# A change to a kernel

A Trainium2 kernel in Tile. Each change is traced through the code before it is run; then its result is given, and at the end why.

## The inputs

From the reference program:

~~~python
kernel_name = 'mk_metaformer_d4_conv_nchw128_50a030'
~~~

The reference program's inputs, by name, type and shape:

~~~text
x: float32 [4, 128, 64, 64]
L0_conv_w_reduce: float32 [32, 128]
L0_conv_b_reduce: float32 [32]
L0_conv_w_span: float32 [392, 32]
L0_conv_b_span: float32 [392]
L0_ffn_W: float32 [128, 128]
L0_ffn_V: float32 [128, 128]
L0_ffn_gamma: float32 [128]
L0_ffn_beta: float32 [128]
L1_conv_w_off: float32 [18, 128, 3, 3]
L1_conv_b_off: float32 [18]
L1_conv_w_mod: float32 [9, 128, 3, 3]
L1_conv_b_mod: float32 [9]
L1_conv_weight: float32 [128, 128, 3, 3]
L1_conv_bias: float32 [128]
L1_ffn_gate_w: float32 [64, 128]
L1_ffn_gate_b: float32 [64]
L1_ffn_weight1: float32 [64, 129, 512]
L1_ffn_weight2: float32 [64, 513, 128]
L2_conv_reweight: float32 [124, 128, 3, 3]
L2_conv_conv_w: float32 [4, 128, 3, 3]
L2_ffn_gate_w: float32 [64, 128]
L2_ffn_gate_b: float32 [64]
L2_ffn_weight1: float32 [64, 129, 512]
L2_ffn_weight2: float32 [64, 513, 128]
L3_conv_w_qkv: float32 [384, 128]
L3_conv_w_out: float32 [128, 128]
L3_conv_b_out: float32 [128]
L3_ffn_router_w: float32 [128, 8]
L3_ffn_router_b: float32 [8]
L3_ffn_expert_w: float32 [8, 128, 128]
L3_ffn_expert_b: float32 [8, 128]
~~~

## The kernel

This version passes the check below. Parts that the changes do not touch are left out, as marked.

~~~python
from contextlib import ExitStack
from functools import partial
import concourse.bass as bass
import concourse.tile as tile
from concourse import mybir
from concourse.masks import make_identity
from concourse._compat import with_exitstack
F32 = mybir.dt.float32
BF16 = mybir.dt.bfloat16
I32 = mybir.dt.int32
U32 = mybir.dt.uint32
AF = mybir.ActivationFunctionType
ALU = mybir.AluOpType
AX = mybir.AxisListType
PSUM = bass.MemoryType.PSUM
ENG = mybir.EngineType
ORDERED = {ENG.PE, ENG.Activation, ENG.DVE, ENG.Pool}
P = 128
B, H, W = 4, 64, 64
N = H * W
CH = 512
NCH = N // CH
ROWS = CH // W
NT = N // P
class Net:
    def __init__(self, tc, ins, out, const, xs):
# ... lines 27 to 29 left out
        self.ident = const.tile([P, P], F32, name="ident")
        make_identity(nc, self.ident)
        self.cent = const.tile([P, P], F32, name="cent")
        nc.vector.tensor_scalar_add(self.cent, self.ident, -1.0 / P)
        self.ewin = const.tile([P, 63], F32, name="ewin")
        nc.vector.memset(self.ewin, 0.0)
        nc.vector.memset(self.ewin[:, 31:32], 1.0 / P)
        self.eps = {}
        for e in (1e-5, 1e-6):
            t = const.tile([P, 1], F32, name=f"eps{len(self.eps)}")
            nc.vector.memset(t, e)
            self.eps[e] = t
    def row_of_ones(self, n, j):
        return self.ident[0:n, j : j + 1].to_broadcast([n, P])
    def chunk(self, b, c):
        return self.xs[:, b, c * CH : (c + 1) * CH]
    def layernorm(self, batches, eps, dst, sb, ps, banks=2, deep=1):
        self.centred(batches, eps, dst, sb, ps, banks, deep)()
    def centred(self, batches, eps, dst, sb, ps, banks=2, deep=1):
        nc = self.nc
        todo = [(b, c) for b in batches for c in range(NCH)]
        n = len(todo)
        pv = ps.tile([P, CH], F32, name="ln_var", tag="pv", bufs=deep)
        squares = []
        for j, (b, c) in enumerate(todo):
            pd = ps.tile([P, CH], F32, name="ln_d", tag="pd", bufs=banks)
            nc.tensor.matmul(pd, self.cent, self.chunk(b, c), start=True, stop=True)
            d = dst(b, c)
            nc.vector.tensor_copy(d, as_shape(pd, d))
            sq = sb.tile([P, CH], F32, name="ln_sq", tag="ln_sq", bufs=4)
            nc.scalar.activation(sq, pd, AF.Square)
            squares.append(sq)
            if j % 4 == 3:
                r = j // 4
                for q in range(4):
                    nc.tensor.matmul(
                        pv[32 * q : 32 * q + 32],
                        self.ewin[:, 31 - r : 63 - r],
                        squares[j - 3 + q],
                        start=r == 0,
                        stop=j == n - 1,
                    )
        rstd = sb.tile([P, CH], F32, name="ln_rstd", tag="ln_rstd", bufs=deep)
        nc.scalar.activation(rstd, pv, AF.Sqrt, bias=self.eps[eps])
        nc.vector.reciprocal(rstd, rstd)
        def scaled():
            for j, (b, c) in enumerate(todo):
                rows = slice(32 * (j % 4), 32 * (j % 4) + 32)
                own = 32 * (j % 4) + j // 4
                pb = ps.tile([P, CH], F32, name="ln_r", tag="pd", bufs=banks)
                nc.tensor.matmul(
                    pb,
                    self.ident[rows, own : own + 1].to_broadcast([32, P]),
                    rstd[rows],
                    start=True,
                    stop=True,
                )
                d = dst(b, c)
                nc.vector.tensor_mul(d, d, as_shape(pb, d))
        return scaled
    def normed(self, b, eps, dst, sb, bank):
        nc = self.nc
        pv = bank("pv")
        squares = []
        def variances(r):
            for q in range(4):
                nc.tensor.matmul(
                    pv[32 * q : 32 * q + 32],
                    self.ewin[:, 31 - r : 63 - r],
                    squares[4 * r + q],
                    start=r == 0,
                    stop=r == 1,
                )
        for c in range(NCH):
            pd = bank()
            nc.tensor.matmul(pd, self.cent, self.chunk(b, c), start=True, stop=True)
            d = dst(c)
            nc.vector.tensor_copy(d, as_shape(pd, d))
            sq = sb.tile([P, CH], F32, name="ln_sq", tag="ln_sq", bufs=6)
            nc.scalar.activation(as_shape(sq, d), d, AF.Square)
            squares.append(sq)
            if c == 5:
                variances(0)
            yield
        variances(1)
        rstd = sb.tile([P, CH], F32, name="ln_rstd", tag="ln_rstd")
        nc.scalar.activation(rstd, pv, AF.Sqrt, bias=self.eps[eps])
        nc.vector.reciprocal(rstd, rstd)
        yield
        for c in range(NCH):
            rows = slice(32 * (c % 4), 32 * (c % 4) + 32)
            own = 32 * (c % 4) + c // 4
            pb = bank()
            nc.tensor.matmul(
                pb, self.ident[rows, own : own + 1].to_broadcast([32, P]), rstd[rows], start=True, stop=True
            )
            d = dst(c)
            nc.vector.tensor_mul(d, d, as_shape(pb, d))
            if c % 2:
                yield
def as_shape(t, like):
    return t.rearrange("p (r w) -> p r w", w=like.shape[2]) if len(like.shape) == 3 else t
def padded_pair(net, pool, pad, name):
    side = H + 2 * pad
    out = []
    for i in range(2):
        t = pool.tile([P, side, side], F32, name=f"{name}{i}", bufs=1)
        net.nc.gpsimd.memset(t, 0.0)
        out.append(t)
    return out
def involution(net):
    tc, nc, ins = net.tc, net.nc, net.ins
    K, DIL, PAD, CR = 7, 2, 6, 32
    SIDE = H + 2 * PAD
    TAPS, BLOCKS = 4, 4
    UNITS = 2 * K
    BAND = 16
    SEEN = BAND + 2 * PAD
    SPAN = BAND * W
    EXTRA = DIL * (TAPS - 1)
    with ExitStack() as ctx:
        dram = ctx.enter_context(tc.tile_pool(name="inv_dram", bufs=1, space=bass.MemoryType.DRAM))
        image = dram.tile([B, P, SIDE * SIDE + EXTRA], F32, name="inv_image")
        reds = dram.tile([B, P, N], F32, name="inv_reds")
        held = ctx.enter_context(tc.tile_pool(name="inv_in", bufs=2))
        wspan = held.tile([P, UNITS * BLOCKS * TAPS * 2], F32, name="wspan", bufs=1)
        bias = held.tile([P, UNITS, BLOCKS], F32, name="bspan", bufs=1)
        def load(band):
            b, r = divmod(band, H // BAND)
            seen = held.tile([P, BLOCKS, SEEN * SIDE], F32, name="inv_seen", tag="inv_seen")
            red = held.tile([P, SPAN], F32, name="inv_red", tag="inv_red")
            nc.sync.dma_start(red, reds[b, :, r * SPAN : (r + 1) * SPAN])
            for blk in range(BLOCKS):
                for k in range(TAPS):
                    first = r * BAND * SIDE + k * DIL
                    nc.sync.dma_start(
                        seen[k * CR : (k + 1) * CR, blk, :],
                        image[b, blk * CR : (blk + 1) * CR, first : first + SEEN * SIDE],
                    )
            return seen, red
        loaded = []
        with tc.tile_pool(name="inv_a", bufs=2) as sb, tc.tile_pool(name="inv_a_ps", bufs=2, space=PSUM) as ps:
            wred = sb.tile([P, TAPS, CR], F32, name="wred", bufs=1)
            bred = sb.tile([P, 1], F32, name="bred", bufs=1)
            for k in range(TAPS):
                nc.sync.dma_start(wred[:, k, :], ins["L0_conv_w_reduce"])
                nc.sync.dma_start(bred[k * CR : (k + 1) * CR], ins["L0_conv_b_reduce"])
            zero = sb.tile([P, PAD * SIDE + EXTRA], F32, name="inv_zero", bufs=1)
            nc.vector.memset(zero, 0.0)
            for b in range(B):
                nc.sync.dma_start(image[b, :, 0 : PAD * SIDE], zero[:, 0 : PAD * SIDE])
                nc.sync.dma_start(image[b, :, (PAD + H) * SIDE : SIDE * SIDE + EXTRA], zero)
            rows = [
                [sb.tile([P, ROWS, SIDE], F32, name=f"inv_rows{i}_{c}", bufs=1) for c in range(NCH)]
                for i in range(2)
            ]
            for i in range(2):
                for t in rows[i]:
                    nc.gpsimd.memset(t, 0.0)
            for k in range(TAPS):
                nc.sync.dma_start(wspan[k * CR : (k + 1) * CR], ins["L0_conv_w_span"])
            for m in range(TAPS * 2):
                nc.sync.dma_start(
                    bias[m * 16 : (m + 1) * 16].rearrange("p u n -> p (u n)"),
                    ins["L0_conv_b_span"][m : m + 1, :].to_broadcast([16, UNITS * BLOCKS]),
                )
            def inside(b, c):
                return rows[b % 2][c][:, :, PAD : PAD + W]
            second = net.centred([0], 1e-6, inside, sb, ps, 4, 2)
            for b in range(B):
                after = net.centred([b + 1], 1e-6, inside, sb, ps, 4, 2) if b + 1 < B else None
                second()
                second = after
                for c in range(NCH):
                    first = (PAD + c * ROWS) * SIDE
                    nc.sync.dma_start(
                        image[b, :, first : first + ROWS * SIDE],
                        rows[b % 2][c].rearrange("p r x -> p (r x)"),
                    )
                    pr = ps.tile([P, CH], F32, name="inv_pr", tag="pr")
                    nc.tensor.matmul(
                        as_shape(pr, inside(b, c)),
                        wred.rearrange("p k r -> p (k r)"),
                        inside(b, c),
                        start=True,
                        stop=True,
                    )
                    rd = sb.tile([P, CH], F32, name="inv_rd", tag="inv_rd")
                    nc.scalar.activation(rd, pr, AF.Identity, bias=bred)
                    nc.sync.dma_start(reds[b, :, c * CH : (c + 1) * CH], rd)
                if b >= B - 2:
                    loaded.append(load(b - (B - 2)))
        sb = ctx.enter_context(tc.tile_pool(name="inv", bufs=2))
        ps = ctx.enter_context(tc.tile_pool(name="inv_ps", bufs=1, space=PSUM))
        wtap = sb.tile([P, UNITS * BLOCKS * TAPS * 2, 16], F32, name="wtap", bufs=1)
        nc.vector.tensor_copy(wtap, wspan.unsqueeze(2).to_broadcast(list(wtap.shape)))
        wtap = wtap.rearrange("p (u n m) c -> p u n (m c)", u=UNITS, n=BLOCKS)
        fold = sb.tile([P, CR], F32, name="inv_fold", bufs=1)
        nc.vector.tensor_copy(fold, net.ident[:, 0:CR])
        for k in range(1, TAPS):
            nc.vector.tensor_add(fold, fold, net.ident[:, k * CR : (k + 1) * CR])
        def make(unit, seen, red, n):
            i, half = divmod(unit, 2)
            m = P - CR * half
            prods = []
            for blk in (2 * n, 2 * n + 1):
                pk = ps.tile([P, 2, CH], F32, name="inv_pk", tag="pk", bufs=3)
                for h in range(2):
                    rg = slice(CR * (2 * (blk % 2) + h), CR * (2 * (blk % 2) + h) + CR)
                    nc.tensor.matmul(
                        pk[0:m, h, :],
# ... lines 241 to 244 left out
                    )
                view = seen[0:m, blk].rearrange("p (r x) -> p r x", x=SIDE)[
                    :, i * DIL : i * DIL + BAND, half * TAPS * DIL : half * TAPS * DIL + W
                ]
                prod = sb.tile([P, 2, CH], F32, name="inv_prod", tag="inv_prod", bufs=8)
                of = prod[0:m].rearrange("p h (r x) -> p (h r) x", x=W)
                by = bias[0:m, unit, blk : blk + 1]
                if blk == 1:
                    nc.scalar.activation(prod[0:m], pk[0:m], AF.Identity, bias=by)
                    nc.gpsimd.tensor_mul(of, view, of)
                else:
                    nc.vector.scalar_tensor_tensor(
                        out=of,
# ... lines 258 to 262 left out
                    )
                prods.append(prod)
            return prods
        def add(unit, po, prods, h):
            m = P - CR * (unit % 2)
            for blk, prod in enumerate(prods):
                nc.tensor.matmul(
                    po[CR * blk : CR * (blk + 1), h, :],
                    fold[0:m],
                    prod[0:m, h, :],
                    start=unit == 0,
                    stop=unit == UNITS - 1,
                )
        with tc.manual_schedule(engines=ORDERED):
            before = None
            for band in range(B * H // BAND):
                b, r = divmod(band, H // BAND)
                seen, red = loaded.pop(0)
                po = ps.tile([P, 2, CH], F32, name="inv_out", tag="out")
                for unit in range(UNITS):
# ... lines 283 to 296 left out
def recurrence(net):
    tc, nc, ins = net.tc, net.nc, net.ins
    LEN, WARM, MOST, BLK = 32, 20, 1.05, 2
    SEGS = N // LEN
    PAIR = B // 2
    PART = CH // LEN
    with (
        tc.tile_pool(name="rnn", bufs=1) as sb,
        tc.tile_pool(name="rnn_y", bufs=3) as yp,
        tc.tile_pool(name="rnn_ps", bufs=2, space=PSUM) as ps,
    ):
        w = sb.tile([P, P], F32, name="rnn_w")
        nc.sync.dma_start(w, ins["L0_ffn_W"])
        wt = sb.tile([P, P], F32, name="rnn_wt")
        nc.sync.dma_start(wt, ins["L0_ffn_Wt"])
        vt = sb.tile([P, P], F32, name="rnn_vt")
        nc.sync.dma_start(vt, ins["L0_ffn_Vt"])
        gb = sb.tile([P, 2], F32, name="rnn_gb")
        nc.sync.dma_start(gb[:, 0:1], ins["L0_ffn_gamma"])
        nc.sync.dma_start(gb[:, 1:2], ins["L0_ffn_beta"])
        xn = sb.tile([P, LEN, B, SEGS], F32, name="rnn_xn")
        ends = [sb.tile([P, PAIR, SEGS + 1], F32, name=f"rnn_ends{g}") for g in range(2)]
        for e in ends:
            nc.gpsimd.memset(e, 0.0)
        stats = sb.tile([P, LEN, nc.vector.BN_STATS_DIM], F32, name="rnn_stats")
        mv = sb.tile([P, nc.vector.BN_AGGR_DIM], F32, name="rnn_mv")
        scale = sb.tile([P, 1], F32, name="rnn_scale")
        shift = sb.tile([P, 1], F32, name="rnn_shift")
        norm = sb.tile([P, 1], F32, name="rnn_norm")
        beyond = sb.tile([1, 2], F32, name="rnn_beyond")
        flag = sb.tile([1, 1], I32, name="rnn_flag")
        def bank(tag="pd"):
            return ps.tile([P, CH], F32, name=f"rnn_{tag}", tag=tag, bufs={"pd": 3, "pv": 1}[tag])
        def statistics(t):
            pw = bank()
            nc.tensor.matmul(pw, wt, xn[:, t].rearrange("p b s -> p (b s)"), start=True, stop=True)
            nc.vector.bn_stats(stats[:, t, :], pw)
        with tc.manual_schedule(engines=ORDERED):
# ... lines 335 to 371 left out
        def inputs(t, g):
            py = ps.tile([P, BLK, PAIR, SEGS], F32, name=f"rnn_py{g}", tag=f"py{g}", bufs=2)
            nc.tensor.matmul(
                py, wt, xn[:, t : t + BLK, g * PAIR : (g + 1) * PAIR, :], start=True, stop=True
            )
            return py
        def sweep(first, add, starts):
            last = list(starts)
            py = [inputs(first, g) for g in range(2)]
            for t0 in range(first, LEN, BLK):
                ys = [
                    yp.tile([P, BLK, PAIR, SEGS], F32, name=f"rnn_y{g}", tag=f"y{g}") for g in range(2)
# ... lines 384 to 401 left out
        def begin():
            return [e[:, :, 0:SEGS] for e in ends]
        with tc.manual_schedule(engines=ORDERED):
# ... lines 405 to 408 left out
        with tc.manual_schedule(engines=ORDERED):
            sweep(0, True, begin())
def deformable(net):
    tc, nc, ins = net.tc, net.nc, net.ins
    KK, PAD = 9, 1
    SIDE = H + 2
    NO = 3 * KK
    Q4 = 4
    BANKS = {"pt": 3, "out": 2, "pd": 1, "pv": 1}
    GATHERED = 16
    with ExitStack() as ctx:
        dram = ctx.enter_context(tc.tile_pool(name="dcn_dram", bufs=1, space=bass.MemoryType.DRAM))
        tables = [dram.tile([SIDE, SIDE, 4, P], F32, name=f"dcn_table{b}") for b in range(B)]
        one = ctx.enter_context(tc.tile_pool(name="dcn", bufs=1))
        sb = ctx.enter_context(tc.tile_pool(name="dcn_s", bufs=2))
        ps = ctx.enter_context(tc.tile_pool(name="dcn_ps", bufs=2, space=PSUM))
        woff = one.tile([P, KK, 32], F32, name="dcn_woff")
# ... lines 426 to 428 left out
        boff = one.tile([P, 1], F32, name="dcn_boff")
# ... lines 430 to 433 left out
        wk = one.tile([P, KK, P], F32, name="dcn_wk")
        nc.sync.dma_start(wk, ins["L1_conv_weight"])
        bias = one.tile([P, 1], F32, name="dcn_bias")
        nc.sync.dma_start(bias, ins["L1_conv_bias"])
        zero = one.tile([SIDE, P], F32, name="dcn_zero")
        nc.vector.memset(zero, 0.0)
        grids = []
        for axis in range(2):
            grid = one.tile([P, NT, KK], I32, name=f"dcn_grid{axis}")
# ... lines 443 to 449 left out
            t = one.tile([P, NT, KK], F32, name=f"dcn_at{axis}")
# ... lines 451 to 453 left out
        def new(name, dtype=F32):
            kept = 2 if name == "idx" or name[0] == "w" else 1
            return sb.tile([P, NT, KK], dtype, name=f"dcn_{name}", tag=f"dcn_{name}", bufs=kept)
        made = {}
        def plan(b):
            xp = pads[b % 2]
            def bank(tag="pd" if b else "pt"):
                return ps.tile([P, CH], F32, name=f"dcn_{tag}", tag=tag, bufs=BANKS[tag])
            def inside(c):
                return xp[:, PAD + c * ROWS : PAD + (c + 1) * ROWS, PAD : PAD + W]
            for q in range(4):
# ... lines 465 to 470 left out
            squares = []
            def variances(r):
                for q in range(4):
                    nc.tensor.matmul(
                        pv[32 * q : 32 * q + 32],
                        net.ewin[:, 31 - r : 63 - r],
                        squares[4 * r + q],
                        start=r == 0,
                        stop=r == 1,
                    )
            for c in range(NCH):
# ... lines 482 to 489 left out
                sq = sb.tile([P, CH], F32, name="ln_sq", tag="ln_sq", bufs=4)
# ... lines 491 to 495 left out
            rstd = sb.tile([P, CH], F32, name="ln_rstd", tag="ln_rstd", bufs=1)
# ... lines 497 to 513 left out
            for c2 in range(NCH // 2):
                xt = sb.tile([W, 2 * ROWS, P], F32, name="dcn_xt", tag="dcn_xt")
# ... lines 516 to 530 left out
            off = sb.tile([P, NT, NO], F32, name="dcn_off", tag="dcn_off", bufs=1)
            for c4 in range(NCH // Q4):
# ... lines 533 to 546 left out
                om = sb.tile([P, CH], F32, name="dcn_om", tag="dcn_om", bufs=1)
# ... lines 548 to 598 left out
        def taken(m, two):
            rows, idx, wq, j, k = m
            gs = []
            for i in two:
                g = sb.tile([P, 4 * P], F32, name="dcn_g", tag="g", bufs=GATHERED)
# ... lines 604 to 610 left out
            def weight(q, i):
                return wq[q][:, j + i, k : k + 1]
            ones, sums = [], []
            for i, g in zip(two, gs):
                s = sb.tile([P, P], F32, name="dcn_one", tag="one", bufs=10)
# ... lines 616 to 624 left out
            for i, g in zip(two, gs):
                s = sb.tile([P, P], F32, name="dcn_sum", tag="sum", bufs=10)
# ... lines 627 to 636 left out
        def joined(pt, two, ones, sums):
            for i, one_, s in zip(two, ones, sums):
                out = pt[:, i * P : (i + 1) * P]
                nc.tensor.matmul(out, one_, net.ident, start=i == 0, stop=False)
                nc.tensor.matmul(out, s, net.ident, start=False, stop=i == 3)
        parts = ps.tile([P, 2, P], F32, name="dcn_part", bufs=1)
        with tc.manual_schedule(engines=ORDERED):
# ... lines 644 to 648 left out
            def at(lag, do, *args):
                later.setdefault(n + lag, []).append(partial(do, *args))
            def turn_back(k, pt, po, b, c):
                st = sb.tile([P, CH], F32, name="dcn_st", tag="st")
                nc.scalar.copy(st, pt)
                at(2, convolve, k, st, po, b, c)
            def convolve(k, st, po, b, c):
                nc.tensor.matmul(po, wk[:, k, :], st, start=k == 0, stop=k == KK - 1)
                if k == KK - 1:
                    at(2, finish, b, c, po)
            def finish(b, c, po):
                xo = net.chunk(b, c)
                nc.vector.scalar_tensor_tensor(out=xo, in0=po, scalar=bias, in1=xo, op0=ALU.add, op1=ALU.add)
            def step():
                nonlocal n
                n += 1
                for do in later.pop(n, ()):
                    do()
                next(side, None)
            for b in range(B):
# ... lines 669 to 672 left out
                for c in range(NCH):
                    po = ps.tile([P, CH], F32, name="dcn_out", tag="out", bufs=BANKS["out"])
                    for k in range(KK):
                        pt = ps.tile([P, CH], F32, name="dcn_pt", tag="pt", bufs=BANKS["pt"])
# ... lines 677 to 684 left out
def expert_choice(net, layer):
    tc, nc, ins = net.tc, net.nc, net.ins
    E, D, HID = 64, P, 512
    NH = HID // P
    EG = 4
    GROUPS = E // EG
    CG = P // EG
    PAIRS = B // 2
    EARLY, LATE = 3, 2
    GONE = -3.0e38
    w1, w2 = ins[f"L{layer}_ffn_weight1"], ins[f"L{layer}_ffn_weight2"]
    with ExitStack() as ctx:
        keep = ctx.enter_context(tc.tile_pool(name="moe", bufs=1))
        early = ctx.enter_context(tc.tile_pool(name="moe_w", bufs=EARLY))
        gate = keep.tile([D, E], F32, name="moe_gate")
        nc.sync.dma_start(gate, ins[f"L{layer}_ffn_gate_w"])
        gbias = keep.tile([P, 1], F32, name="moe_gbias")
        b2 = keep.tile([P, D], F32, name="moe_b2")
# ... lines 703 to 705 left out
        b1 = keep.tile([E, HID], F32, name="moe_b1")
        nc.sync.dma_start(b1, w1[:, D, :])
        b1t = keep.tile([P, NH, E], F32, name="moe_b1t")
        pooled = keep.tile([P, E, CG], F32, name="moe_pooled")
        nc.gpsimd.memset(pooled, 0.0)
        acts = [keep.tile([P, NH, EG, CG], F32, name=f"moe_act{i}") for i in range(2)]
        for t in acts:
            nc.gpsimd.memset(t, 0.0)
        FROM = E - EG
        back = keep.tile([P, PAIRS, FROM + P], F32, name="moe_back")
# ... lines 716 to 719 left out
        chosen = [keep.tile([P, N], F32, name=f"moe_chosen{i}") for i in range(PAIRS)]
        totals = [keep.tile([P, 1], F32, name=f"moe_total{i}") for i in range(PAIRS)]
        cgate = keep.tile([D, E], F32, name="moe_cgate")
        def load(g):
            wp = early if g % (EARLY + LATE) < EARLY else late
            e0 = g * EG
            t1 = wp.tile([D, EG, HID], F32, name="moe_w1", tag="w1")
            nc.sync.dma_start(t1, w1[e0 : e0 + EG, 0:D, :].rearrange("e d h -> d e h"))
            t2 = wp.tile([P, EG, NH * D], F32, name="moe_w2", tag="w2")
            nc.sync.dma_start(t2, w2[e0 : e0 + EG, 0:HID, :].rearrange("e (p i) o -> p e (i o)", i=NH))
            return t1, t2
        weights = [load(g) for g in range(EARLY)]
        with (
            tc.tile_pool(name="moe_a", bufs=2) as sb,
            tc.tile_pool(name="moe_a_ps", bufs=3, space=PSUM) as ps,
            tc.manual_schedule(engines=ORDERED),
        ):
            def bank(tag, name):
                return ps.tile([P, CH], F32, name=f"moe_{name}", tag=tag, bufs=3 if tag in "ab" else 1)
            stats = {}
            def stat(p, j):
                if j == 0:
                    stats[p] = (bank("pv", "pv"), [])
                pv, squares = stats[p]
                pd = bank("a", "pd")
                nc.tensor.matmul(pd, net.cent, net.chunk(2 * p + j // NCH, j % NCH), start=True, stop=True)
                sq = sb.tile([P, CH], F32, name="moe_sq", tag="moe_sq", bufs=6)
                nc.scalar.activation(sq, pd, AF.Square)
                squares.append(sq)
                if j % 4 == 1 and j > 4:
                    variances(p, j // 4 - 1)
            def variances(p, r):
                pv, squares = stats[p]
                for q in range(4):
                    nc.tensor.matmul(
                        pv[32 * q : 32 * q + 32],
                        net.ewin[:, 31 - r : 63 - r],
                        squares[4 * r + q],
                        start=r == 0,
                        stop=r == 3,
                    )
            rstds, turned = {}, {}
            def scales(p):
                variances(p, 3)
                rstd = sb.tile([P, CH], F32, name="moe_rstd", tag="moe_rstd")
                nc.scalar.activation(rstd, stats[p][0], AF.Sqrt, bias=net.eps[1e-5])
                rstds[p] = rstd
            def inverted(p):
                nc.vector.reciprocal(rstds[p], rstds[p])
            def turn_scales(p):
                pt = bank("a", "pr")
                for k in range(4):
                    nc.tensor.transpose(pt[:, k * P : (k + 1) * P], rstds[p][:, k * P : (k + 1) * P], net.ident)
                turned[p] = sb.tile([P, 2, NCH, 4], F32, name="moe_turned", tag="moe_turned")
                nc.vector.tensor_copy(
                    turned[p].rearrange("p i (a q) k -> p k q (i a)", q=4),
                    pt.rearrange("p (k q r) -> p k q r", q=4, r=32)[:, :, :, 0:4],
                )
# ... lines 778 to 799 left out
            def largest(p):
                top = sb.tile([P, 8], F32, name="moe_top", tag="moe_top")
                nc.vector.max(out=top, in_=chosen[p])
                neg = sb.tile([P, 1], F32, name="moe_neg", tag="moe_neg")
                nc.vector.tensor_scalar_mul(neg, top[:, 0:1], -1.0)
                tops[p] = (top, neg)
            def exponentials(p):
                exps[p] = sb.tile([P, N], F32, name="moe_exp", tag="moe_exp", bufs=1)
                nc.scalar.activation(exps[p], chosen[p], AF.Exp, bias=tops[p][1], accum_out=totals[p])
            def choose(p):
                lg = chosen[p]
                nc.vector.match_replace(out=lg, in_to_replace=tops[p][0], in_values=lg, imm_value=GONE)
                nc.vector.reciprocal(totals[p], totals[p])
                nc.vector.scalar_tensor_tensor(
                    out=lg, in0=lg, scalar=GONE, in1=exps[p], op0=ALU.is_equal, op1=ALU.mult
                )
                diags[p] = sb.tile([P, P], F32, name="moe_diag", tag="moe_diag")
                nc.vector.tensor_scalar_mul(diags[p], net.ident, totals[p])
            accs = {}
            def pool(p, t, on_scalar):
# ... lines 820 to 826 left out
                tt = sb.tile([P, 3, P], F32, name="moe_tt", tag="moe_tt", bufs=3)
# ... lines 828 to 840 left out
            def gather(p, t, tt):
                for i in range(2):
                    half = slice(i * E, (i + 1) * E)
                    nc.tensor.matmul(
                        accs[p][:, half],
                        tt[:, 1 + i, :],
                        tt[:, 0, half],
                        start=t == 0 and i == 0,
                        stop=t == NT - 1 and i == 1,
                    )
            def centre(p):
                raw = sb.tile([P, 2 * E], F32, name="moe_raw", tag="moe_raw")
                nc.scalar.copy(raw, accs[p])
                pc = bank("a", "pc")[:, 0 : 2 * E]
                nc.tensor.matmul(pc, net.cent, raw, start=True, stop=True)
                nc.vector.tensor_copy(
                    pooled[:, :, 2 * p : 2 * p + 2], pc.rearrange("p (i e) -> p e i", e=E)
                )
# ... lines 859 to 905 left out
        ob = ctx.enter_context(tc.tile_pool(name="moe_out", bufs=1))
        ots = [ob.tile([P, D], F32, name=f"moe_ot{i}") for i in range(PAIRS)]
        with (
            tc.tile_pool(name="moe_b", bufs=2) as sb,
            tc.tile_pool(name="moe_b_ps", bufs=2, space=PSUM) as ps,
            tc.tile_pool(name="moe_w_b", bufs=LATE) as late,
            tc.manual_schedule(engines=ORDERED),
        ):
            def first(g):
                e0 = g * EG
                t1, t2 = weights.pop(0) if weights else load(g)
                ph = ps.tile([P, HID], F32, name="moe_ph", tag="ph")
                for j in range(EG):
                    nc.tensor.matmul(
                        ph[j * CG : (j + 1) * CG], pooled[:, e0 + j, :], t1[:, j, :], start=True, stop=True
                    )
                hs = sb.tile([P, HID], F32, name="moe_hs", tag="hs")
                nc.scalar.copy(hs, ph)
                return hs, t2
            def turn(g, hs):
                e0 = g * EG
                pt = ps.tile([P, NH, EG, CG], F32, name="moe_pt2", tag="pt2")
                for i in range(NH):
                    nc.tensor.transpose(pt[:, i].rearrange("p j k -> p (j k)"), hs[:, i:HID:NH], net.ident)
                hid = sb.tile([P, NH, EG, B], F32, name="moe_hid", tag="hid")
# ... lines 931 to 938 left out
            def second(g, act, t2):
                po = ps.tile([P, D], F32, name="moe_po", tag="po")
                for i in range(NH):
                    for j in range(EG):
                        nc.tensor.matmul(
                            po[j * CG : (j + 1) * CG],
                            act[:, i, j, :],
                            t2[:, j, i * D : (i + 1) * D],
                            start=i == 0,
                            stop=i == NH - 1,
                        )
                out = sb.tile([P, D], F32, name="moe_outs", tag="outs", bufs=3)
                nc.vector.tensor_copy(out, po)
                return out
            handed = ps.tile([P, PAIRS, D], F32, name="moe_handed", tag="handed", bufs=1)
            def hand(g, out):
                for p in range(PAIRS):
                    nc.tensor.matmul(
                        handed[:, p, :],
                        back[:, p, FROM - EG * g : FROM - EG * g + P],
                        out,
                        start=g == 0 and p == 0,
                        stop=g == GROUPS - 1 and p == PAIRS - 1,
                    )
# ... lines 963 to 975 left out
        with tc.tile_pool(name="moe_c_ps", bufs=8, space=PSUM) as ps:
            for p in range(PAIRS):
                for c in range(NCH):
                    for i in range(2):
                        py = ps.tile([P, CH], F32, name="moe_py", tag="py")
# ... lines 981 to 986 left out
def convolution(net):
    tc, nc, ins = net.tc, net.nc, net.ins
    KK, PAD, CLIPPED = 9, 1, 124
    with tc.tile_pool(name="conv", bufs=2) as sb, tc.tile_pool(name="conv_ps", bufs=2, space=PSUM) as ps:
        wk = sb.tile([P, KK, P], F32, name="conv_w", bufs=1)
# ... lines 992 to 997 left out
        def bank(tag="pd"):
            return ps.tile([P, CH], F32, name=f"conv_{tag}", tag=tag, bufs={"pd": 4, "po": 3, "pv": 1}[tag])
        def clipped(b):
            def inside(c):
                return pads[b % 2][:, PAD + c * ROWS : PAD + (c + 1) * ROWS, PAD : PAD + W]
            for n, _ in enumerate(net.normed(b, 1e-6, inside, sb, bank)):
                if n > NCH:
                    c2 = n - NCH - 1
                    for c in (2 * c2, 2 * c2 + 1):
                        nc.vector.tensor_scalar(inside(c), inside(c), -1.0, 1.0, op0=ALU.max, op1=ALU.min)
                yield
        with tc.manual_schedule(engines=ORDERED):
# ... lines 1010 to 1026 left out
def attention(net):
    tc, nc, ins = net.tc, net.nc, net.ins
    HEADS, DH = 4, 32
    SCALE = DH ** (-0.5)
    QT = CH // P
    NG = B * NCH
    LEAD = 6
    with ExitStack() as ctx:
        dram = ctx.enter_context(tc.tile_pool(name="att_dram", bufs=1, space=bass.MemoryType.DRAM))
        waiting = [dram.tile([P, N], F32, name=f"att_waiting{b}") for b in range(B)]
        one = ctx.enter_context(tc.tile_pool(name="att", bufs=1))
        wo = one.tile([P, P], F32, name="att_wo")
        nc.sync.dma_start(wo, ins["L3_conv_w_out"])
        bo = one.tile([P, 1], F32, name="att_bo")
        nc.sync.dma_start(bo, ins["L3_conv_b_out"])
        ones_b = one.tile([P, P], BF16, name="att_ones_b")
        nc.vector.memset(ones_b, 1.0)
        ones_f = one.tile([P, DH], F32, name="att_ones_f")
        nc.vector.memset(ones_f, 1.0)
        ident_b = one.tile([P, P], BF16, name="att_ident_b")
        nc.vector.tensor_copy(ident_b, net.ident)
        parts = one.tile([P, QT, P], BF16, name="att_parts")
        nc.vector.memset(parts, 0.0)
        cw = one.tile([P, 3 * P], F32, name="att_cw")
        with tc.tile_pool(name="att_w", bufs=1) as wp, tc.tile_pool(name="att_w_ps", bufs=1, space=PSUM) as ps:
            wqkv = wp.tile([P, 3 * P], F32, name="att_wqkv")
            nc.sync.dma_start(wqkv, ins["L3_conv_w_qkv"])
            pw = ps.tile([P, CH], F32, name="att_pw")
            nc.tensor.matmul(pw[:, 0 : 3 * P], net.cent, wqkv, start=True, stop=True)
            nc.vector.tensor_copy(cw, pw[:, 0 : 3 * P])
        sb = ctx.enter_context(tc.tile_pool(name="att_s", bufs=2))
        ps = ctx.enter_context(tc.tile_pool(name="att_ps", bufs=1, space=PSUM))
        def bank(tag, dtype=F32):
            return ps.tile([P, CH], dtype, name=f"att_{tag}", tag=tag, bufs={"sc": 3}.get(tag, 1))
        def banks():
            return ps.tile([P, 2, CH], F32, name="att_mx", tag="mx", bufs=2)
        def new_query():
            return sb.tile([P, CH], F32, name="att_q", tag="att_q", bufs=3)
        def pair():
            return sb.tile([P, 2, CH], F32, name="att_pair", tag="att_pair", bufs=1)
        state = {}
        def project(b):
            ks = sb.tile([P, N], F32, name="att_k", tag="att_k")
            scale = sb.tile([P, CH], F32, name="att_scale", tag="att_scale", bufs=1)
            turned = sb.tile([P, NCH, QT], F32, name="att_turned", tag="att_turned")
# ... lines 1072 to 1136 left out
        def query(b, c):
            q = new_query()
            nc.sync.dma_start(q, waiting[b][:, c * CH : (c + 1) * CH])
            state[b][1][c] = q
        vals = {}
        def values(b, c):
            if c == 0:
                vals[b] = one.tile([P, NT, P], F32, name="att_vals", tag="att_vals")
            pv = bank("sc").rearrange("p (t c) -> p t c", c=P)
            for t in range(QT):
                tok = slice((QT * c + t) * P, (QT * c + t + 1) * P)
                nc.tensor.matmul(pv[:, t, :], net.xs[:, b, tok], cw[:, 2 * P : 3 * P], start=True, stop=True)
            nc.vector.tensor_mul(
                vals[b][:, QT * c : QT * (c + 1), :],
                pv,
                state[b][2][:, c, :].unsqueeze(2).to_broadcast([P, QT, P]),
            )
        lows = {}
        def pass_a(g):
# ... lines 1156 to 1158 left out
            low = sb.tile([P, QT, HEADS], F32, name="att_low", tag="att_low")
            for t in range(QT):
                most = sb.tile([P, HEADS, NCH], F32, name="att_most", tag="att_most")
# ... lines 1162 to 1185 left out
        def finish_a(low, left):
            part = parts.rearrange("p t (h j) -> p t h j", h=HEADS)
            left = left.rearrange("p (t h) -> p t h", h=HEADS)
            nc.vector.tensor_copy(left, low)
            for j in range(3):
                nc.vector.tensor_copy(part[:, :, :, j], left)
                if j < 2:
                    nc.vector.tensor_sub(left, left, part[:, :, :, j])
        def bring(g):
            pt = bank("sc", BF16)
            for t in range(QT):
                nc.tensor.transpose(pt[:, t * P : (t + 1) * P], parts[:, t, :], ident_b)
            rows = sb.tile([P, CH], BF16, name="att_rows", tag="att_rows")
            nc.vector.tensor_copy(rows, pt)
            lows[g] = rows
        def lowered(g, h, upto):
            pe = bank("sc")
            lower(pe, g, h, slice(0, upto))
            return pe
        def lower(pe, g, h, cols):
            r = slice(h * DH, (h + 1) * DH)
            nc.tensor.matmul(pe[:, cols], ones_b[r], lows[g][r, cols], start=cols.start == 0, stop=False)
# ... lines 1208 to 1220 left out
        def add_up(block, t, ex):
            name = "sum" if t % 3 == 1 else "acc"
            if t < 2:
                block[name] = sb.tile([P, HEADS, CH], F32, name=f"att_{name}", tag=f"att_{name}", bufs=2)
                if t == 1:
                    nc.sync.dma_start(block["sum"], ex)
                else:
                    nc.gpsimd.tensor_copy(block["acc"], ex)
            elif t % 3 == 1:
                nc.gpsimd.dma_start(block["sum"], ex, accum_op=ALU.add)
            else:
                nc.gpsimd.tensor_add(block["acc"], block["acc"], ex)
        def join(block):
            nc.gpsimd.dma_start(block["sum"], block["acc"], accum_op=ALU.add)
        def take(block):
            block["hidden"] = sb.tile([P, CH], F32, name="att_hidden", tag="att_hidden", bufs=1)
            nc.scalar.copy(block["hidden"], block["pv"])
        def total(block):
            po = bank("sc")
            for h in range(HEADS):
                nc.tensor.matmul(
                    po[h * DH : (h + 1) * DH], ones_f, block["sum"][:, h, :], start=True, stop=True
                )
            block["inv"] = sb.tile([P, CH], F32, name="att_inv", tag="att_inv", bufs=1)
            nc.vector.tensor_copy(block["inv"], po)
        def invert(block, i):
            part = block["inv"][:, i * P : (i + 1) * P]
            nc.vector.reciprocal(part, part)
        def scale(block):
            nc.gpsimd.tensor_mul(block["hidden"], block["hidden"], block["inv"])
        def project_out(block, g):
            po = bank("sc")
            for h in range(HEADS):
                r = slice(h * DH, (h + 1) * DH)
                nc.tensor.matmul(po[r], wo[:, r], block["hidden"], start=True, stop=True)
            xo = net.chunk(*divmod(g, NCH))
            nc.vector.scalar_tensor_tensor(out=xo, in0=po, scalar=bo, in1=xo, op0=ALU.add, op1=ALU.add)
        with tc.manual_schedule(engines=ORDERED):
# ... lines 1259 to 1270 left out
            def at(slot, do, *args):
                queue.setdefault(slot, []).append(partial(do, *args))
            first = lowered(0, 2, CH // 2)
            before = None
            for g in range(NG):
# ... lines 1276 to 1280 left out
                for t in range(NT):
                    slot = g * NT + t
                    ex = sb.tile([P, HEADS, CH], F32, name="att_ex", tag="att_ex", bufs=5)
# ... lines 1284 to 1335 left out
def top2_experts(net):
    tc, nc, ins = net.tc, net.nc, net.ins
    E, Q4 = 8, 4
    QUADS = B * NCH // Q4
    with ExitStack() as ctx:
        one = ctx.enter_context(tc.tile_pool(name="top2", bufs=1))
        sb = ctx.enter_context(tc.tile_pool(name="top2_s", bufs=2))
        ps = ctx.enter_context(tc.tile_pool(name="top2_ps", bufs=2, space=PSUM))
        wr = one.tile([P, 32], F32, name="top2_wr")
        nc.sync.dma_start(wr, ins["L3_ffn_router_w"])
        br = one.tile([P, 1, E], F32, name="top2_br")
        nc.sync.dma_start(br[:, 0, :], ins["L3_ffn_router_b"].to_broadcast([P, E]))
        be = one.tile([P, Q4, P], F32, name="top2_be")
        nc.sync.dma_start(be, ins["L3_ffn_expert_b"].rearrange("r (q c) -> r q c", c=P))
        we = one.tile([P, E, P], F32, name="top2_we")
        nc.sync.dma_start(we, ins["L3_ffn_expert_w"].rearrange("e d c -> d e c"))
        number = one.tile([P, 16, E], I32, name="top2_number")
        nc.gpsimd.iota(number, pattern=[[0, 16], [1, E]], base=-E, channel_multiplier=0)
        rank = one.tile([P, 16, E], F32, name="top2_rank")
        nc.vector.tensor_scalar_mul(rank, number, -1.0)
        gates = []
        for i in range(2):
            t = one.tile([P, Q4, P], F32, name=f"top2_gates{i}")
            nc.vector.memset(t, 0.0)
            gates.append(t)
        def bank(tag):
            return ps.tile([P, CH], F32, name=f"top2_{tag}", tag=tag, bufs={"pw": 4}.get(tag, 2))
        def small(name, last=1):
            shape = [P, 16, last] if last > 1 else [P, 16]
            return sb.tile(shape, F32, name=f"top2_{name}", tag=f"top2_{name}")
        def of_token(t):
            return t.unsqueeze(2).to_broadcast([P, 16, E])
        def first_best(lg, name):
            most = small(f"most{name}")
            nc.vector.tensor_reduce(most, lg, AX.X, ALU.max)
            hit = small(f"hit{name}", E)
            nc.vector.tensor_tensor(hit, lg, of_token(most), ALU.is_equal)
            nc.vector.tensor_mul(hit, hit, rank)
            place = small(f"place{name}")
            nc.vector.tensor_reduce(place, hit, AX.X, ALU.max)
            nc.vector.tensor_tensor(hit, rank, of_token(place), ALU.is_equal)
            return most, hit
        def choose(pt, g):
            v = pt.rearrange("p (k q c) -> p k q c", k=Q4, q=Q4)
            rstd = sb.tile([P, Q4, Q4], F32, name="top2_rstd", tag="top2_rstd")
# ... lines 1381 to 1411 left out
        def prepare(quad):
            b, r = divmod(quad, NCH // Q4)
            d = sb.tile([P, Q4, CH], F32, name="top2_d", tag="top2_d")
            squares = []
            for q in range(Q4):
# ... lines 1417 to 1419 left out
                sq = sb.tile([P, CH], F32, name="top2_sq", tag="top2_sq", bufs=4)
# ... lines 1421 to 1430 left out
            lt = sb.tile([P, CH], F32, name="top2_lt", tag="top2_lt")
# ... lines 1432 to 1443 left out
            gt = sb.tile([P, CH], F32, name="top2_gt", tag="top2_gt")
# ... lines 1445 to 1447 left out
        def gated(quad, q, i):
# ... lines 1449 to 1458 left out
            for j in range(4):
                xg = sb.tile([P, CH], F32, name="top2_xg", tag="top2_xg", bufs=9)
# ... lines 1461 to 1464 left out
        with tc.manual_schedule(engines=ORDERED):
# ... lines 1466 to 1484 left out
PHASES = (
# ... lines 1486 to 1495 left out
def metaformer(ctx, tc, ins, out):
    nc = tc.nc
    const = ctx.enter_context(tc.tile_pool(name="const", bufs=1))
    xs = const.tile([P, B, N], F32, name="xs")
    for b in range(B):
        nc.sync.dma_start(xs[:, b, :], ins["x"][b])
    net = Net(tc, ins, out, const, xs)
    for phase in PHASES:
        phase(net)
# ... lines 1505 to 1507 left out
    def column(v):
        return v.reshape(-1, 1)
    def taps(v):
        return v.reshape(v.shape[0], v.shape[1], 9).transpose(1, 2, 0)
# ... lines 1512 to 1536 left out
    bias = np.zeros((4, 4, 4, 2, 4, P), np.float32)
# ... lines 1538 to 1541 left out
def kernel(**inputs):
# ... lines 1543 to 1546 left out
    for name, v in laid_out(inputs).items():
        arrays[f"in_{name}"] = v
        ins[name] = nc.dram_tensor(
            f"in_{name}", v.shape, mybir.dt.from_np(v.dtype), kind="ExternalInput"
        ).ap()
    out = nc.dram_tensor("out", (B, P, N), F32, kind="ExternalOutput").ap()
# ... lines 1553 to 1557 left out
~~~

## The check

Each version is built for the chip and then run in the instruction-level simulator with its race detector on. The run must end, and the outputs must be finite and agree with the reference within bounds. A version can fail by a data race, a semaphore race, a deadlock, NaN or inf, wrong values, a read of memory that it has not written, or a refusal by the build. The simulator fills memory that was never written with NaN and refuses most reads of bytes that still belong to an earlier tile. Tile gives a tile its slot at its first write; tiles of one tag take their slots in the order in which the code first writes them, while other ready work may be reordered; a deadlock over slots is found when the kernel is built.

## Change 1, to the kernel above

~~~diff
--- before.py
+++ after.py
@@ -127,6 +127,62 @@
             nc.vector.tensor_mul(d, d, as_shape(pb, d))
             if c % 2:
                 yield
+    def normed_groups(self, n, eps, sb, bank, scaled, by_scalar, ahead=2):
+        nc = self.nc
+        PN = n * NCH
+        ds, rstds = {}, {}
+        def stat(p, j, pv, squares):
+            pd = bank()
+            nc.tensor.matmul(pd, self.cent, self.chunk(n * p + j // NCH, j % NCH), start=True, stop=True)
+            d = sb.tile([P, CH], F32, name="ln_d", tag="ln_d", bufs=PN + ahead)
+            if by_scalar[p]:
+                nc.scalar.copy(d, pd)
+            else:
+                nc.vector.tensor_copy(d, pd)
+            sq = sb.tile([P, CH], F32, name="ln_sq", tag="ln_sq", bufs=6)
+            nc.scalar.activation(sq, pd, AF.Square)
+            squares.append(sq)
+            ds[p, j] = d
+        def variances(r, pv, squares):
+            for q in range(4):
+                nc.tensor.matmul(
+                    pv[32 * q : 32 * q + 32],
+                    self.ewin[:, 31 - r : 63 - r],
+                    squares[4 * r + q],
+                    start=r == 0,
+                    stop=r == PN // 4 - 1,
+                )
+        def scale(p, r):
+            pbs = []
+            for q in range(4):
+                rows = slice(32 * q, 32 * q + 32)
+                own = 32 * q + r
+                pb = bank("pb")
+                nc.tensor.matmul(
+                    pb, self.ident[rows, own : own + 1].to_broadcast([32, P]), rstds[p][rows], start=True, stop=True
+                )
+                pbs.append(pb)
+            for q, pb in enumerate(pbs):
+                j = 4 * r + q
+                scaled(n * p + j // NCH, j % NCH, ds.pop((p, j)), pb)
+        for p in range(B // n):
+            pv, squares = bank("pv"), []
+            for j in range(PN):
+                stat(p, j, pv, squares)
+                if j % 4 == 1 and j > 4:
+                    variances(j // 4 - 1, pv, squares)
+                if p and j % 4 == 3 and j > 4:
+                    scale(p - 1, j // 4 - 1)
+            variances(PN // 4 - 1, pv, squares)
+            rstd = sb.tile([P, CH], F32, name="ln_rstd", tag="ln_rstd", bufs=2)
+            nc.scalar.activation(rstd, pv, AF.Sqrt, bias=self.eps[eps])
+            nc.vector.reciprocal(rstd, rstd)
+            rstds[p] = rstd
+        scale(B // n - 2, PN // 4 - 1)
+        yield
+        for r in range(PN // 4):
+            scale(B // n - 1, r)
+            yield
 def as_shape(t, like):
     return t.rearrange("p (r w) -> p r w", w=like.shape[2]) if len(like.shape) == 3 else t
 def padded_pair(net, pool, pad, name):
@@ -179,13 +235,9 @@
             for b in range(B):
                 nc.sync.dma_start(image[b, :, 0 : PAD * SIDE], zero[:, 0 : PAD * SIDE])
                 nc.sync.dma_start(image[b, :, (PAD + H) * SIDE : SIDE * SIDE + EXTRA], zero)
-            rows = [
-                [sb.tile([P, ROWS, SIDE], F32, name=f"inv_rows{i}_{c}", bufs=1) for c in range(NCH)]
-                for i in range(2)
-            ]
-            for i in range(2):
-                for t in rows[i]:
-                    nc.gpsimd.memset(t, 0.0)
+            rows = [sb.tile([P, ROWS, SIDE], F32, name=f"inv_rows{i}", bufs=1) for i in range(8)]
+            for t in rows:
+                nc.gpsimd.memset(t, 0.0)
             for k in range(TAPS):
                 nc.sync.dma_start(wspan[k * CR : (k + 1) * CR], ins["L0_conv_w_span"])
             for m in range(TAPS * 2):
@@ -193,32 +245,27 @@
                     bias[m * 16 : (m + 1) * 16].rearrange("p u n -> p (u n)"),
                     ins["L0_conv_b_span"][m : m + 1, :].to_broadcast([16, UNITS * BLOCKS]),
                 )
-            def inside(b, c):
-                return rows[b % 2][c][:, :, PAD : PAD + W]
-            second = net.centred([0], 1e-6, inside, sb, ps, 4, 2)
-            for b in range(B):
-                after = net.centred([b + 1], 1e-6, inside, sb, ps, 4, 2) if b + 1 < B else None
-                second()
-                second = after
-                for c in range(NCH):
-                    first = (PAD + c * ROWS) * SIDE
-                    nc.sync.dma_start(
-                        image[b, :, first : first + ROWS * SIDE],
-                        rows[b % 2][c].rearrange("p r x -> p (r x)"),
-                    )
-                    pr = ps.tile([P, CH], F32, name="inv_pr", tag="pr")
-                    nc.tensor.matmul(
-                        as_shape(pr, inside(b, c)),
-                        wred.rearrange("p k r -> p (k r)"),
-                        inside(b, c),
-                        start=True,
-                        stop=True,
-                    )
-                    rd = sb.tile([P, CH], F32, name="inv_rd", tag="inv_rd")
-                    nc.scalar.activation(rd, pr, AF.Identity, bias=bred)
-                    nc.sync.dma_start(reds[b, :, c * CH : (c + 1) * CH], rd)
-                if b >= B - 2:
-                    loaded.append(load(b - (B - 2)))
+            def bank(tag="pd"):
+                return ps.tile([P, CH], F32, name=f"inv_{tag}", tag=tag, bufs={"pd": 2, "pv": 1, "pb": 4, "pr": 1}[tag])
+            def scaled(b, c, d, pb):
+                row = rows[(b * NCH + c) % len(rows)]
+                inside = row[:, :, PAD : PAD + W]
+                nc.vector.tensor_mul(inside, as_shape(d, inside), as_shape(pb, inside))
+                first = (PAD + c * ROWS) * SIDE
+                nc.sync.dma_start(
+                    image[b, :, first : first + ROWS * SIDE], row.rearrange("p r x -> p (r x)")
+                )
+                pr = bank("pr")
+                nc.tensor.matmul(
+                    as_shape(pr, inside), wred.rearrange("p k r -> p (k r)"), inside, start=True, stop=True
+                )
+                rd = sb.tile([P, CH], F32, name="inv_rd", tag="inv_rd", bufs=3)
+                nc.scalar.activation(rd, pr, AF.Identity, bias=bred)
+                nc.sync.dma_start(reds[b, :, c * CH : (c + 1) * CH], rd)
+            with tc.manual_schedule(engines=ORDERED):
+                for n, _ in enumerate(net.normed_groups(1, 1e-6, sb, bank, scaled, (False, True, False, True), 4)):
+                    if n == 0:
+                        loaded += [load(0), load(1)]
         sb = ctx.enter_context(tc.tile_pool(name="inv", bufs=2))
         ps = ctx.enter_context(tc.tile_pool(name="inv_ps", bufs=1, space=PSUM))
         wtap = sb.tile([P, UNITS * BLOCKS * TAPS * 2, 16], F32, name="wtap", bufs=1)
~~~

### Trace

1. Hunks in order.
 - Hunk 1 adds `normed_groups`. It uses SBUF tags `ln_d` (bufs `PN + ahead`), `ln_sq` (6) and `ln_rstd` (2), and banks `pd`, `pv`, `pb`.
 - Hunk 2 replaces the 16 `inv_rows` tiles with 8, still zeroed on gpsimd.
 - Hunk 3 replaces the `centred` loop with `bank`, `scaled` and a `manual_schedule(engines=ORDERED)` loop over `normed_groups(1, 1e-6, sb, bank, scaled, ..., 4)`. `inv_rd` goes to 3 bufs, and the loads of bands 0 and 1 happen at the first yield.

2. PSUM. Each `[P, CH]` F32 tile is 2048 bytes, one bank. The tags give pd 2 + pv 1 + pb 4 + pr 1 = 8 banks. The Trainium skill (PSUM) gives 8 per partition. It fits exactly.

3. Operand legality.
 - `nc.scalar.copy(d, pd)` and the Square read PSUM on ScalarE, which is legal.
 - `tensor_mul(inside, d, pb)` has one PSUM input, which VectorE allows. Both its SBUF start and its output start are at partition 0.
 - The pr matmul takes `wred` as [128, 128] and `inside` as 8 x 64 = 512 columns, one bank.
 - The variance matmuls write 32 partitions each, with `start=r == 0` per quadrant. Each quadrant's bits are cleared separately, so four open groups are safe.

4. Is the rotation of the eight row tiles sound? `(b * 8 + c) % 8 = c`, so batch b+1 chunk c reuses the tile of batch b chunk c. The multiply writes only columns 6 to 69, so the zero borders stay. Tile tracks the earlier DMA read as a WAR dependency. This closes on the tracked tile `row`.

5. SBUF space during `inv_a`, in bytes per partition. Const holds:
 - `xs` 4 x 4096 x 4 = 65536
 - `ident` 512, `cent` 512, `ewin` 252, two eps 8
 - sum 66820

6. Pool `inv_in` is open at the same time:
 - `wspan` 14 x 4 x 4 x 2 x 4 = 1792
 - `bspan` 14 x 4 x 4 = 224
 - `inv_seen` 4 x 28 x 76 x 4 = 34048, two bufs 68096
 - `inv_red` 1024 x 4 = 4096, two bufs 8192
 - sum 78304, running total 145124

7. Pool `inv_a` after the change:
 - `wred` 512, `bred` 4
 - `inv_zero` (6 x 76 + 6) x 4 = 1848
 - rows 8 x (8 x 76 x 4 = 2432) = 19456
 - `ln_d` 12 x 2048 = 24576
 - `ln_sq` 6 x 2048 = 12288
 - `ln_rstd` 2 x 2048 = 4096
 - `inv_rd` 3 x 2048 = 6144
 - sum 68924, total 145124 + 68924 = 214048

8. The Trainium skill (SBUF) gives 224 KiB active less 16 KiB of DMA-descriptor scratch, 208 KiB, which is 212992 bytes. The new total is 1056 bytes above, before any padding. Does the passing version fit by the same count? Its rows took 16 x 2432 = 38912, it had no `ln_d`, `ln_sq` was 4 x 2048 = 8192 and `inv_rd` 4096. The change is -19456 + 24576 + 4096 + 2048 = +11264, so it stood at 202784 and fitted.

9. Is 212992 plausible as the real limit? The attention phase serves as a test.
 - Const is 66820.
 - `att` is 512 + 4 + 256 + 128 + 256 + 1024 + 1536 + 16384 = 20100.
 - `att_s` printed tags are q 6144, pair 4096, k 32768, scale 2048, turned 256, low 128, most 256, rows 2048, sum and acc 32768, hidden 2048, inv 2048, ex 40960, which is 125568.
 - The sum is 212488, 504 bytes below 212992.
 The passing kernel is therefore consistent with that limit. It does not show that no larger one is configured, since part of `kernel` is left out. Tags hidden in `project` and `pass_a` could also add to this figure.

10. Could some of those tiles not coexist? `held` is entered before `inv_a`, and `load` allocates from it inside the `inv_a` block (`loaded += [load(0), load(1)]`). Both its bufs belong to the pool throughout. `inv_a` closes only after the loop, and const is open for the whole kernel. Nothing overlaps.

11. The loop of `normed_groups` with n = 1: PN = 8, four groups.
 - `if p and j % 4 == 3 and j > 4` holds only at j = 7, giving `scale(p - 1, 0)`.
 - After the loop comes `scale(2, 1)`, then `scale(3, 0)` and `scale(3, 1)`.
 - `scale(0, 1)` and `scale(1, 1)` are never called. For n = 2 the pattern would be complete: r = 0, 1, 2 inside and 3 after.
 - So `image` and `reds` for batches 0 and 1, chunks 4 to 7, are never written, although the involution loads them. That is a second fault, reached only in simulation.

12. `ln_d` slots, 12 in number.
 - p = 0 writes 8 tiles. Those with j = 4 to 7 have no reader and free themselves after the copy. p = 1 therefore still finds four slots, and p = 2 finds room too.
 - At p = 3 all eight tiles of p = 2 await `scale(2, 0)` and `scale(2, 1)`. Tiles (3,0) to (3,3) take the last four slots.
 - The ScalarE copy into (3,4) needs a slot freed by the VectorE multiply of `scale(2, 0)`. Its pb matmul stands on PE after the stat matmul of (3,7).
 - That matmul needs a `pd` bank freed by the copy of (3,5), which is behind (3,4) on ScalarE. With PE and Activation in `ORDERED` this is a cycle, a third fault.

13. Ranking. The space overflow follows from pool sizes alone, which are fixed once the tiles are traced; the slot cycle appears only when instructions are scheduled, and the unwritten DRAM only when run. The forecast is a build refusal for lack of SBUF space, by a margin of 1056 bytes. If the true limit is slightly larger, the slot deadlock of step 12 would come first instead. Passing would need all three findings to be wrong.

Verdict before the run: the build refuses it (chance of passing: 2 in 100).

### Result

The version was refused by the build.

~~~text
ValueError: Not enough space for pool "inv_a" with 67.34375 kb per partition, max_allocated=0 in MemoryType.SB. There was 66.0625 kb per partition left
  Pool allocated at kernel.py:227
  line 1601, in kernel: metaformer(tc, ins, out)
~~~

## Trying a fix

Steps 7 and 8 found it: their 68924 bytes, padded, are the 67.34375 kb of "inv_a", against 66.0625 kb left, 1312 bytes short. Dropping one `ln_d` slot suffices, provided `scale` also runs earlier and for every group, which mends steps 11 and 12.

~~~diff
--- before.py
+++ after.py
@@ -172,6 +172,6 @@
                 if j % 4 == 1 and j > 4:
                     variances(j // 4 - 1, pv, squares)
-                if p and j % 4 == 3 and j > 4:
-                    scale(p - 1, j // 4 - 1)
+                if p and j % 4 == ahead - 1:
+                    scale(p - 1, j // 4)
             variances(PN // 4 - 1, pv, squares)
             rstd = sb.tile([P, CH], F32, name="ln_rstd", tag="ln_rstd", bufs=2)
@@ -179,5 +179,4 @@
             nc.vector.reciprocal(rstd, rstd)
             rstds[p] = rstd
-        scale(B // n - 2, PN // 4 - 1)
         yield
         for r in range(PN // 4):
@@ -264,5 +263,5 @@
                 nc.sync.dma_start(reds[b, :, c * CH : (c + 1) * CH], rd)
             with tc.manual_schedule(engines=ORDERED):
-                for n, _ in enumerate(net.normed_groups(1, 1e-6, sb, bank, scaled, (False, True, False, True), 4)):
+                for n, _ in enumerate(net.normed_groups(1, 1e-6, sb, bank, scaled, (False, True, False, True), 3)):
                     if n == 0:
                         loaded += [load(0), load(1)]
~~~

With `ahead` at 3 the pool needs 65.34375 kb of 66.0625. Scaling follows j = 2 and j = 6, so `ln_d` peaks at exactly 8 + 3 = 11 live tiles, the count it has, and both groups of every batch reach `image` and `reds`. In code order every other tag also finds a free slot, `ln_sq` at its limit of 6. The risk is this lack of slack, and the new ordered block. Chance of passing: 85 in 100.

The patched version passed the check.

The run confirms that the lines together build and give right values; the patched version was not run on a chip. The patch cures the fault and keeps the eight row tiles, the banks and the ordered block, but gives up one tile of lead in `ln_d`. No run tested the changed `scale` calls alone. The condition `j % 4 == ahead - 1` now works only for `ahead` from 1 to 4, which the code does not assert.

## Why change 1 failed

Pools open together must fit the partition at once, as the refusal itself shows; the Trainium skill (SBUF) gives about 208 KiB usable. Before the change the smaller `ln_sq` and `inv_rd`, and the absence of `ln_d`, kept `inv_a` within what const and `inv_in` leave, although its sixteen row tiles took twice the room of the eight.

On a chip. The build refuses this version, so no program exists and nothing reaches a chip.

The trace in hindsight. Steps 5 to 8 decided it. Step 13's "by a margin of 1056 bytes" is false: the shortage is 1312. The pool count lacked 36 bytes of padding, and the message's space left is 220 bytes below 212992 - 145124; 60 of these are padding of `ewin` and the eps tiles, 160 are not explained by printed lines. Step 12's "p = 1 therefore still finds four slots" is false: four unused and four freed make eight.

Step 9's limit was tested only against printed tags, while left-out lines may add to the sum, so it is supported only approximately. The missing `scale(0, 1)` and `scale(1, 1)` and the `ln_d` cycle follow from the code but were not run. The patched version has neither: `scale(p - 1, j // 4)` runs at j = 2 and j = 6, covering both groups and freeing four slots before (p, 3) and (p, 7) are written.

To carry over. When a change adds tiles, sizes or bufs to a pool that is open together with others, add every tag's tile size times its bufs, padded to 32 bytes, and compare with what the pools beneath leave, even where another buffer was cut.
